# A change to a kernel

A Trainium2 kernel in raw Bass. Each change is traced through the code before it is run; then its result is given, and at the end why.

## The inputs

From the reference program:

~~~python
kernel_name = 'mk_cond_seq_d1_seqx_r4_557c2a'
_drawn_inputs = setup_inputs
def setup_inputs(seed: int=0):
    np.random.seed(seed)
    _w = jnp.asarray
    def _rec_inputs():
        import jax
        import jax.numpy as jnp
        _rk = jax.random.key(seed)
        x = -1.528e-05 + 0.9999 * jax.random.normal(jax.random.fold_in(_rk, 1), (64, 64, 512), jnp.float32)
        _lenS = 64 - jax.random.randint(jax.random.fold_in(_rk, 7), (64,), 0, max(1, 64 // 4) + 1, jnp.int32)
        _lenS2 = 64 - jax.random.randint(jax.random.fold_in(_rk, 8), (64,), 0, max(1, 64 // 4) + 1, jnp.int32)
        itok_B_1_2 = jax.random.randint(jax.random.fold_in(_rk, 11), (64,), 1, 3, jnp.int32)
        return (x, itok_B_1_2)
    x, itok_B_1_2 = _rec_inputs()
    def _L0_cond_setup():
        import jax, jax.numpy as jnp
        import numpy as np
        B, S, H = (8, 512, 512)
        BN = 256
        E = 3
        LN_EPS = 1e-05
        key = jax.random.key(seed)
        ks = jax.random.split(key, 8)
        stream = jax.random.randint(ks[0], (B,), 0, E, dtype=jnp.int32)
        hidden_states = jax.random.normal(ks[1], (B, S, H), dtype=jnp.float32)
        W_down = jax.random.normal(ks[2], (E, H, BN), dtype=jnp.float32) * 0.02
        b_down = jnp.zeros((E, BN), dtype=jnp.float32)
        W_up = jax.random.normal(ks[3], (E, BN, H), dtype=jnp.float32) * 0.02
        b_up = jnp.zeros((E, H), dtype=jnp.float32)
        ln_w = jnp.ones((E, H), dtype=jnp.float32)
        ln_b = jnp.zeros((E, H), dtype=jnp.float32)
        return {'stream': stream, 'hidden_states': hidden_states, 'W_down': W_down, 'b_down': b_down, 'W_up': W_up, 'b_up': b_up, 'ln_w': ln_w, 'ln_b': ln_b}
    _L0_cond_all = _L0_cond_setup()
    _L0_cond_in = {k: v for k, v in _L0_cond_all.items() if k in ('W_down', 'b_down', 'W_up', 'b_up', 'ln_w', 'ln_b')}
    del _L0_cond_all
    return {'x': x, 'itok_B_1_2': itok_B_1_2, 'L0_cond_W_down': _L0_cond_in['W_down'], 'L0_cond_b_down': _L0_cond_in['b_down'], 'L0_cond_W_up': _L0_cond_in['W_up'], 'L0_cond_b_up': _L0_cond_in['b_up'], 'L0_cond_ln_w': _L0_cond_in['ln_w'], 'L0_cond_ln_b': _L0_cond_in['ln_b']}
def setup_inputs(seed=0):
    import zlib
    import numpy as np
    out = dict(_drawn_inputs(seed))
    spreads = {'L0_cond_b_down': (0.0, 0.413),
     'L0_cond_b_up': (0.0, 0.1),
     'L0_cond_ln_w': (1.0, 0.2),
     'L0_cond_ln_b': (0.0, 0.1)}
    factors = {}
    for name, (base, spread) in spreads.items():
        noise = np.random.default_rng([zlib.crc32(name.encode()), seed]).standard_normal(out[name].shape)
        drawn = base * np.exp(spread * noise) if base else spread * noise
        out[name] = jnp.asarray(drawn.astype(out[name].dtype))
    for name, factor in factors.items():
        out[name] = (out[name] * factor).astype(out[name].dtype)
    return out
~~~

## The kernel

This version passes the check below. Lines that stand in the diff are not repeated here, as marked.

~~~python
from contextlib import ExitStack
import concourse.bass as bass
from concourse import mybir
F32 = mybir.dt.float32
F32R = mybir.dt.float32r
I32 = mybir.dt.int32
ALU = mybir.AluOpType
ACT = mybir.ActivationFunctionType
P = 128
LN_EPS = 1e-5
def adapter_program(nc, x, itok, w_down, b_down, w_up, b_up, ln_w, ln_b, out):
    B, S, H = x.shape
    E, _, BN = w_down.shape
    assert 2 * S == P and H % P == 0 and BN % P == 0 and B & (B - 1) == 0
# ... lines 15 to 20 stand in the diff
    assert RANGE * SLOTS < 2 ** 24
    TO_EVEN = 1.5 * 2 ** 24
    LAST = TILES - 2
    FAR = 8
    DEEP = 4
    PAR = 2
    UNROLL = FAR
    STORE_A_LAG = FAR + 8
# ... lines 29 to 35 stand in the diff
        def ps(name, shape, dt=F32):
            return ctx.enter_context(nc.psum_tensor(name, shape, dt))
        def sem(name):
# ... lines 39 to 47 stand in the diff
        batch_col = sb("batch_col", [B, 1])
        wd = sb("wd", [P, E, KH, BN])
        wd_hi = sb("wd_hi", [P, E * KH * BN], F32R)
        wd_lo = sb("wd_lo", [P, E * KH * BN], F32R)
        wu = sb("wu", [P, E, KB, H])
        wu_hi = sb("wu_hi", [P, E * KB * H], F32R)
        wu_lo = sb("wu_lo", [P, E * KB * H], F32R)
        bd_rows = sb("bd_rows", [P, E * BN])
        bu_rows = sb("bu_rows", [P, E * H])
        lnw_rows = sb("lnw_rows", [P, E * H])
# ... lines 58 to 65 stand in the diff
        count = sb("count", [B, E - 1])
        even_count = sb("even_count", [B, E - 1])
        behind = sb("behind", [B, E - 1])
        slots_before = sb("slots_before", [B, E - 1])
        ahead = sb("ahead", [B, 1])
        pos = sb("pos", [B, 1])
        code = sb("code", [B, 1])
        key_col = sb("key_col", [B, 1])
        onehot = sb("onehot", [B, SLOTS])
        zero_row = sb("zero_row", [1, SLOTS])
        key_filled = sb("key_filled", [1, 1 + SLOTS], I32)
        key_f = sb("key_f", [1, 1 + SLOTS])
        slot_batch = sb("slot_batch", [1, SLOTS], I32)
        slot_batch_f = sb("slot_batch_f", [1, SLOTS])
        slot_same = sb("slot_same", [1, SLOTS])
# ... lines 81 to 86 stand in the diff
        xT_lo = sb("xT_lo", [P, PAR, KH * P], F32R)
        hb = sb("hb", [P, PAR, BN])
        g = sb("g", [P, PAR, BN])
        gT_hi = sb("gT_hi", [P, PAR, KB * P], F32R)
        gT_lo = sb("gT_lo", [P, PAR, KB * P], F32R)
        r_stats = sb("r_stats", [P, DEEP, 6])
        r_mv = sb("r_mv", [P, DEEP, 2])
        var_eps = sb("var_eps", [P, DEEP])
        rstd = sb("rstd", [P, DEEP])
        scaled = sb("scaled", [P, DEEP, H])
        normed = sb("normed", [P, PAR, H])
        res = sb("res", [P, FAR, H])
        xT_ps = [ps(f"xT_ps{i}", [P, KH * P]) for i in range(PAR)]
        hg_ps = [ps(f"hg_ps{i}", [P, 2 * BN]) for i in range(PAR)]
        h_ps = [hg[:, 0:BN] for hg in hg_ps]
        gT_ps = [hg[:, BN:2 * BN] for hg in hg_ps]
        y_ps = [ps(f"y_ps{i}", [P, H]) for i in range(YBANKS)]
        key_ps = hg_ps[1]
        bd_banks = [y_ps[E][:], hg_ps[0][:, 0:E * BN - H]]
# ... lines 106 to 118 stand in the diff
        w_hi_ready = sem("w_hi_ready")
        wd_lo_ready = sem("wd_lo_ready")
        wu_lo_ready = sem("wu_lo_ready")
        x_in = [sem(f"x_in{i}") for i in range(FAR)]
        xT_ready = sem("xT_ready")
        xhi_ready = sem("xhi_ready")
        xlo_ready = sem("xlo_ready")
        h_ready = sem("h_ready")
        hb_ready = sem("hb_ready")
        g_ready = sem("g_ready")
        gT_ready = sem("gT_ready")
        ghi_ready = sem("ghi_ready")
        glo_ready = sem("glo_ready")
        y_ready = sem("y_ready")
        xb_ready = sem("xb_ready")
        spread = sem("spread")
        bd_ready = sem("bd_ready")
        bu_ready = sem("bu_ready")
        seeded = sem("seeded")
        stats_ready = sem("stats_ready")
        mv_ready = sem("mv_ready")
        var_ready = sem("var_ready")
        rstd_ready = sem("rstd_ready")
        scaled_ready = sem("scaled_ready")
        normed_ready = sem("normed_ready")
        res_ready = sem("res_ready")
        last_ready = sem("last_ready")
        stored = [sem(f"stored{i}") for i in range(FAR)]
        def ds(start, n):
            return bass.ds(start, n)
        def expert_of(eng, t):
            return nc.values_load(tile_expert[0:1, ds(t, 1)], engines=[eng.engine], min_val=0, max_val=E - 1,
                                  skip_runtime_bounds_check_because="the sort clamps the experts")
        def landed_count(t, c):
            return 32 * (t // FAR + 1) if isinstance(t, int) else t * (32 // FAR) + 32 - (32 // FAR) * (c % FAR)
        def tiles(eng, step, first, last):
            whole = (last + 1 - first) // UNROLL
            with eng.Fori(0, whole) as k:
                for c in range(UNROLL):
                    step(k * UNROLL + (first + c), (first + c) % UNROLL)
            for t in range(first + whole * UNROLL, last + 1):
                step(t, t % UNROLL)
        def from_tile(t, n):
            return not isinstance(t, int) or t >= n
        def exists(t):
            return not isinstance(t, int) or 0 <= t < TILES
        def rows_of(vector, rows):
# ... lines 166 to 174 stand in the diff
                                     wd_hi[:, part].bitcast(F32), ALU.subtract)
        def w_up_low(eng, e):
            part = slice(e * KB * H, (e + 1) * KB * H)
            return eng.tensor_tensor(wu_lo[:, part], wu[:, e, :, :].rearrange("p c n -> p (c n)"),
                                     wu_hi[:, part].bitcast(F32), ALU.subtract)
# ... lines 180 to 187 stand in the diff
            def entries(t, first, n):
                sp.reg_load(io_regs[:n], io_table[0:1, ds(3 * t + first, n)])
                return [sp.snap(reg, min_val=0, max_val=B - 1) for reg in io_regs[:n]]
            def load(t, c, batches):
                if from_tile(t, FAR):
                    sp.wait_ge(xT_ready, t - FAR + 1)
                    sp.wait_ge(xb_ready, t - FAR + 1)
                for half in range(2):
                    batch = x[ds(batches[half], 1), :, :].rearrange("a s h -> (a s) h")
                    sp.dma_start(x_sb[half * S:(half + 1) * S, c % FAR, :], batch).then_inc(x_in[c % FAR], 16)
            def store(t, c, batch):
                if isinstance(t, int) and t >= LAST:
                    sp.wait_ge(last_ready, t - LAST + 1)
                else:
# ... lines 202 to 214 stand in the diff
            for t in range(5, STORE_A_LAG):
                load(t, t, entries(t, 0, 2))
            sp.wait_ge(slots_ready, 3)
            def body(t, c):
                batch_a, batch_b, out_a = entries(t, 0, 3)
                load(t, c, (batch_a, batch_b))
                store(t - STORE_A_LAG, c - STORE_A_LAG, out_a)
            tiles(sp, body, STORE_A_LAG, TILES - 1)
            sp.reg_load(last_regs, slot_store[0:1, SLOTS - 2 * EARLY:SLOTS - 1])
            for t in range(TILES - STORE_A_LAG, TILES - EARLY):
                store(t, t, *entries(t + STORE_A_LAG, 2, 1))
            for i in range(EARLY):
                t = TILES - EARLY + i
                store(t, t, sp.snap(last_regs[2 * i], min_val=0, max_val=B - 1))
            for i in range(FAR):
                sp.wait_ge(stored[i], 32 * len(range(i, TILES, FAR)))
        @block.gpsimd
        def _(pool):
# ... lines 233 to 243 stand in the diff
            pool.affine_select(out=ident[:], in_=ident[:], compare_op=ALU.not_equal, fill=1.0, base=0,
                               pattern=[[-1, P]], channel_multiplier=1).then_inc(const_ready, 1)
            pool.wait_ge(slots_ready, 2)
            def add_bias(t, c):
                e = expert_of(pool, t)
                pool.wait_ge(x_in[c % FAR], landed_count(t, c))
                if from_tile(t, DEEP):
                    pool.wait_ge(seeded, t - DEEP + 1)
                pool.tensor_tensor(xb[:, c % DEEP, :], x_sb[:, c % FAR, :], bu_rows[:, ds(e * H, H)],
                                   ALU.add).then_inc(xb_ready, 1)
            def power(t, c):
                pool.wait_ge(var_ready, t + 1)
                pool.tensor_tensor(rstd[:, c % DEEP:c % DEEP + 1], var_eps[:, c % DEEP:c % DEEP + 1], half_neg[:],
                                   ALU.pow).then_inc(rstd_ready, 1)
            def shift(t, c):
                e = expert_of(pool, t)
                pool.wait_ge(normed_ready, t + 1)
                if from_tile(t, FAR):
                    pool.wait_ge(stored[c % FAR], landed_count(t - FAR, c))
                pool.tensor_tensor(res[:, c % FAR, :], normed[:, c % PAR, :], lnb_rows[:, ds(e * H, H)],
                                   ALU.add).then_inc(res_ready, 1)
            pool.wait_ge(bu_ready, E)
            for t in range(DEEP):
                add_bias(t, t)
            pool.wait_ge(lnb_in, 16)
            def body(t, c):
                if exists(t - 1):
                    shift(t - 1, c - 1)
                power(t, c)
                add_bias(t + DEEP, c + DEEP)
# ... lines 274 to 282 stand in the diff
        @block.scalar
        def _(act):
            act.dma_start(itok_all_i[:], rows_of(itok, B)).then_inc(itok_in, 16)
            for e in range(E):
                load_w_down(act, e)
            act.wait_ge(const_ready, 1)
            act.activation(gelu_junk[:], half_neg[:], ACT.Gelu)
            def place(t):
                return nc.values_load(slot_store[0:1, ds(2 * t + 1, 1)], engines=[act.engine], min_val=0,
                                      max_val=B - 1,
                                      skip_runtime_bounds_check_because="the DMA skips what is beyond B - 1")
            def store(t, c, batch=None):
                if batch is None:
                    batch = place(t)
                if isinstance(t, int) and t >= LAST:
                    act.wait_ge(last_ready, t - LAST + 1)
                else:
                    act.wait_ge(res_ready, t + 1)
                act.dma_start(out[ds(batch, 1), :, :].rearrange("a s h -> (a s) h"), res[S:P, c % FAR, :],
                              bounds_check="skip_entire_dma").then_inc(stored[c % FAR], 16)
            def x_hi(t, c):
                act.wait_ge(xT_ready, t + 1)
                act.copy(xT_hi[:, c % PAR, :], xT_ps[c % PAR][:]).then_inc(xhi_ready, 1)
            def gelu(t, c):
                act.wait_ge(hb_ready, t + 1)
                act.activation(g[:, c % PAR, :], hb[:, c % PAR, :], ACT.Gelu).then_inc(g_ready, 1)
            def g_hi(t, c):
                act.wait_ge(gT_ready, t + 1)
                act.copy(gT_hi[:, c % PAR, :], gT_ps[c % PAR]).then_inc(ghi_ready, 1)
            def seed(t, c):
                act.wait_ge(xb_ready, t + 1)
                if from_tile(t, YBANKS):
                    act.wait_ge(scaled_ready, t - YBANKS + 1)
                act.copy(y_ps[c % YBANKS][:], xb[:, c % DEEP, :]).then_inc(seeded, 1)
            def rescale(t, c):
                act.wait_ge(scaled_ready, t + 1)
                act.wait_ge(rstd_ready, t + 1)
                if from_tile(t, PAR):
                    act.wait_ge(res_ready, t - PAR + 1)
                act.activation(normed[:, c % PAR, :], scaled[:, c % DEEP, :], ACT.Copy,
                               scale=rstd[:, c % DEEP:c % DEEP + 1]).then_inc(normed_ready, 1)
            def wd_high(e):
                act.wait_ge(wd_in[e], 16)
                act.copy(wd_hi[:, e * KH * BN:(e + 1) * KH * BN],
                         wd[:, e, :, :].rearrange("p c n -> p (c n)")).then_inc(w_hi_ready, 1)
            def wu_high(e):
                act.wait_ge(wu_in[e], 16)
                act.copy(wu_hi[:, e * KB * H:(e + 1) * KB * H],
                         wu[:, e, :, :].rearrange("p c n -> p (c n)")).then_inc(w_hi_ready, 1)
            def keep_down_bias(part):
                act.wait_ge(spread, part + 1)
                n = bd_banks[part].shape[1]
                act.copy(bd_rows[:, part * H:part * H + n], bd_banks[part]).then_inc(bd_ready, 1)
# ... lines 336 to 357 stand in the diff
                    g_hi(t - 1, c - 1)
                if from_tile(t, STORE_B_LAG):
                    store(t - STORE_B_LAG, c - STORE_B_LAG)
                gelu(t, c)
                x_hi(t + 2, c + 2)
# ... lines 363 to 372 stand in the diff
            gelu(last - 1, last - 1)
            rescale(last - 4, last - 4)
            store(last - 7, last - 7)
            g_hi(last - 1, last - 1)
            seed(last, last)
            gelu(last, last)
            rescale(last - 3, last - 3)
            store(last - 6, last - 6)
            g_hi(last, last)
            rescale(last - 2, last - 2)
            store(last - 5, last - 5)
            store(last - 4, last - 4)
            store(last - 3, last - 3)
            for t, batch in zip(range(TILES - EARLY, TILES), last_places):
                store(t, t, batch)
        @block.vector
        def _(dve):
            steps = [0]
            def link(ins):
                steps[0] += 1
                ins.then_inc(sorting, 1)
# ... lines 394 to 414 stand in the diff
            dve.tensor_scalar(key_col[:], pos[:], float(RANGE), code[:], ALU.mult, ALU.add)
            dve.tensor_scalar(onehot[:], slot_row[:], pos[:], None, ALU.is_equal).then_inc(key_ready, 1)
            dve.wait_ge(key_ready, 2)
            link(dve.tensor_tensor_scan(key_filled[:, 1:1 + SLOTS], key_ps[0:1, 0:SLOTS], zero_row[:], 0.0,
                                        ALU.max, ALU.max))
# ... lines 420 to 427 stand in the diff
            link(dve.tensor_tensor(slot_same[:], key_f[:, 1:1 + SLOTS], key_f[:, 0:SLOTS], ALU.is_equal))
# ... lines 429 to 443 stand in the diff
                                  ALU.subtract).then_inc(xlo_ready, 1)
            def down_bias(t, c, e=None):
                if e is None:
                    e = expert_of(dve, t)
                dve.wait_ge(h_ready, t + 1)
                dve.tensor_tensor(hb[:, c % PAR, :], h_ps[c % PAR], bd_rows[:, ds(e * BN, BN)],
                                  ALU.add).then_inc(hb_ready, 1)
            def g_lo(t, c):
                dve.wait_ge(ghi_ready, t + 1)
                dve.tensor_tensor(gT_lo[:, c % PAR, :], gT_ps[c % PAR], gT_hi[:, c % PAR, :].bitcast(F32),
                                  ALU.subtract).then_inc(glo_ready, 1)
            def stats(t, c):
                dve.wait_ge(y_ready, t + 1)
                dve.bn_stats(r_stats[:, c % DEEP, :], y_ps[c % YBANKS][:]).then_inc(stats_ready, 1)
            def mean_var(t, c):
                dve.bn_aggr(r_mv[:, c % DEEP, :], r_stats[:, c % DEEP, :]).then_inc(mv_ready, 1)
            def variance(t, c):
                dve.wait_ge(mv_ready, t + 1)
                dve.tensor_scalar(var_eps[:, c % DEEP:c % DEEP + 1], r_mv[:, c % DEEP, 1:2], LN_EPS, None,
                                  ALU.add).then_inc(var_ready, 1)
            def scale(t, c, e=None):
                if e is None:
                    e = expert_of(dve, t)
                if isinstance(t, int) and t == 0:
                    dve.wait_ge(lnw_in, 16)
                dve.wait_ge(mv_ready, t + 1)
                if from_tile(t, DEEP):
                    dve.wait_ge(normed_ready, t - DEEP + 1)
                dve.scalar_tensor_tensor(out=scaled[:, c % DEEP, :], in0=y_ps[c % YBANKS][:],
                                         scalar=r_mv[:, c % DEEP, 0:1], in1=lnw_rows[:, ds(e * H, H)],
                                         op0=ALU.subtract, op1=ALU.mult).then_inc(scaled_ready, 1)
            def shift_last(t, e):
                dve.wait_ge(scaled_ready, t + 1)
                dve.wait_ge(rstd_ready, t + 1)
                dve.wait_ge(stored[t % FAR], landed_count(t - FAR, t))
                dve.scalar_tensor_tensor(out=res[:, t % FAR, :], in0=scaled[:, t % DEEP, :],
                                         scalar=rstd[:, t % DEEP:t % DEEP + 1], in1=lnb_rows[:, ds(e * H, H)],
                                         op0=ALU.mult, op1=ALU.add).then_inc(last_ready, 1)
            def wu_low(e):
                dve.wait_ge(w_hi_ready, E + e + 1)
                w_up_low(dve, e).then_inc(wu_lo_ready, 1)
            x_lo(0, 0)
            wu_low(0)
# ... lines 487 to 497 stand in the diff
                    stats(t - 1, c - 1)
                if exists(t):
                    g_lo(t, c)
                if exists(t - 1):
                    dve.wait_ge(stats_ready, t)
                if exists(t + 1):
                    down_bias(t + 1, c + 1, near[3])
                if exists(t - 1):
                    mean_var(t - 1, c - 1)
                if exists(t - 1):
                    variance(t - 1, c - 1)
                if exists(t + 2):
                    x_lo(t + 2, c + 2)
                if exists(t - 1):
                    scale(t - 1, c - 1, near[1])
# ... lines 513 to 518 stand in the diff
            g_lo(last, last)
            dve.wait_ge(stats_ready, last)
            mean_var(last - 1, last - 1)
            variance(last - 1, last - 1)
            scale(last - 1, last - 1, e_last[1])
            stats(last, last)
# ... lines 525 to 564 stand in the diff
                        mm = pe.matmul(h, x_half[:, c % PAR, k * P:(k + 1) * P], w_half[:, ds(w0 + k * BN, BN)],
                                       start=(w_half is wd_hi and x_half is xT_hi and k == 0),
                                       stop=(x_half is xT_lo and k == KH - 1))
                mm.then_inc(h_ready, 1)
            def transpose_g(t, c):
                pe.wait_ge(g_ready, t + 1)
                for k in range(KB):
                    mm = pe.transpose(gT_ps[c % PAR][:, k * P:(k + 1) * P], g[:, c % PAR, k * P:(k + 1) * P], ident[:])
                mm.then_inc(gT_ready, 1)
            def up(t, c, e):
# ... lines 575 to 584 stand in the diff
                    for k in range(KB):
                        mm = pe.matmul(y_ps[c % YBANKS][:], g_half[:, c % PAR, k * P:(k + 1) * P],
                                       w_half[:, ds(w0 + k * H, H)], start=False,
                                       stop=(n == 2 and k == KB - 1), skip_group_check=True)
# ... lines 589 to 596 stand in the diff
            e0, e1 = experts_from(0)
            transpose_g(0, 0)
            down(1, 1, e1)
            transpose_x(2, 2)
            up(0, 0, e0)
            transpose_x(3, 3)
            def body(t, c):
                e_up, e_down = experts_from(t)
                transpose_g(t, c)
                down(t + 1, c + 1, e_down)
                if exists(t + 3):
                    transpose_x(t + 3, c + 3)
                up(t, c, e_up)
            body(1, 1)
# ... lines 611 to 617 stand in the diff
        'L0_cond_ln_b']
def kernel(**inputs):
    import numpy as _np
    import concourse.bacc as _bacc
    from concourse import mybir as _mybir
    from concourse.bass_utils import run_bass_kernel_spmd as _run
    nc = _bacc.Bacc("TRN2", target_bir_lowering=False, num_devices=1)
    arrays, args = {}, []
    for name in _INS:
        a = _np.ascontiguousarray(inputs[name])
        arrays[f"in_{name}_dram"] = a
        args.append(nc.dram_tensor(f"in_{name}_dram", a.shape, _mybir.dt.from_np(a.dtype), kind="ExternalInput").ap())
    shape = inputs['x'].shape
    args.append(nc.dram_tensor("out_dram", shape, _mybir.dt.float32, kind="ExternalOutput").ap())
    adapter_program(nc, *args)
    r = _run(nc, [arrays], core_ids=[0])
    return r.results[0]["out_dram"]
~~~

## The check

Each version is built for the chip and then run in the instruction-level simulator with its race detector on. The run must end, and the outputs must be finite and agree with the reference within bounds. A version can fail by a data race, a semaphore race, a deadlock, NaN or inf, wrong values, a read of memory that it has not written, or a refusal by the build. The simulator fills memory that was never written with NaN and refuses most reads of bytes that still belong to an earlier tile. The race detector takes semaphore waits and drains, with what follows from them, as order. Queue order serves between TensorE's matmuls and transposes, except in the row-tile case below; on another engine it does not order a compute instruction's write after an earlier compute instruction's read, whatever the distance. It also counts as data races, when nothing orders them, two engines on one PSUM bank and 32-partition quadrant, reads included; two matmuls from different row tiles of one tiling mode into one bank and quadrant; and two Pool instructions in which different Q7 cores both read or both write the same 16 partitions, the cores being counted from each operand's start partition. A wait on an engine's compute instruction covers its earlier compute instructions. Most reads of SBUF or PSUM bytes last written under another tensor's name are refused, padding included.

## Change 1, to the kernel above

~~~diff
--- before.py
+++ after.py
@@ -15,6 +15,7 @@
     assert E == 3
     KH = H // P
     KB = BN // P
+    B_ROWS = E + E * H // BN
     TILES = (B + E - 1) // 2
     SLOTS = 2 * TILES
     RANGE = 1 << (E * B - 1).bit_length()
@@ -29,7 +30,7 @@
     STORE_B_LAG = 6
     YBANKS = 4
     EARLY = 3
-    WARM_UPS_AFTER = 5
+    WARM_UPS_BEFORE, WARM_UPS_AFTER = 3, 1
     with ExitStack() as ctx:
         def sb(name, shape, dt=F32):
             return ctx.enter_context(nc.sbuf_tensor(name, shape, dt))
@@ -39,9 +40,11 @@
             return ctx.enter_context(nc.semaphore(name))
         ident = sb("ident", [P, P])
         half_neg = sb("half_neg", [P, 1])
-        ones_row = sb("ones_row", [1, P])
-        bd_flat = sb("bd_flat", [1, E * BN])
-        bu_flat = sb("bu_flat", [1, E * H])
+        top_row = sb("top_row", [1, E], I32)
+        biases = sb("biases", [B_ROWS, BN])
+        biases_hi = sb("biases_hi", [B_ROWS, BN], F32R)
+        biases_lo = sb("biases_lo", [B_ROWS, BN], F32R)
+        pick = sb("pick", [B_ROWS, B_ROWS, P], F32R)
         gelu_junk = sb("gelu_junk", [P, 1])
         before = sb("before", [B, B])
         slot_row = sb("slot_row", [B, SLOTS])
@@ -58,8 +61,8 @@
         lnb_rows = sb("lnb_rows", [P, E * H])
         itok_all_i = sb("itok_all_i", [B, B], I32)
         itok_all = sb("itok_all", [B, B])
+        itok_own_i = sb("itok_own_i", [B, 1], I32)
         itok_own = sb("itok_own", [B, 1])
-        own_only = sb("own_only", [B, B])
         same_before = sb("same_before", [B, B])
         rank = sb("rank", [B, 1])
         of_expert = sb("of_expert", [B, E - 1, B])
@@ -81,6 +84,7 @@
         slot_store = sb("slot_store", [1, SLOTS], I32)
         io_table = sb("io_table", [1, 3 * (TILES + STORE_A_LAG)], I32)
         tile_expert = sb("tile_expert", [1, TILES], I32)
+        up_down = sb("up_down", [1, 2 * TILES], I32)
         x_sb = sb("x_sb", [P, FAR, H])
         xb = sb("xb", [P, DEEP, H])
         xT_hi = sb("xT_hi", [P, PAR, KH * P], F32R)
@@ -106,13 +110,14 @@
         itok_in = sem("itok_in")
         wd_in = [sem(f"wd_in{e}") for e in range(E)]
         wu_in = [sem(f"wu_in{e}") for e in range(E)]
-        bd_in = sem("bd_in")
-        bu_in = sem("bu_in")
+        biases_in = sem("biases_in")
         lnw_in = sem("lnw_in")
         lnb_in = sem("lnb_in")
         const_raw = sem("const_raw")
         const_ready = sem("const_ready")
-        ones_ready = sem("ones_ready")
+        pick_ready = sem("pick_ready")
+        biases_hi_ready = sem("biases_hi_ready")
+        biases_lo_ready = sem("biases_lo_ready")
         sorting = sem("sorting")
         key_ready = sem("key_ready")
         slots_ready = sem("slots_ready")
@@ -166,9 +171,10 @@
             flat = vector if len(vector.shape) == 1 else vector.rearrange("e n -> (e n)")
             return flat.rearrange("(a n) -> a n", a=1).broadcast_to([rows, flat.shape[0]])
         def load_w_down(eng, e):
-            eng.dma_start(wd[:, e, :, :], w_down[e].rearrange("(c p) n -> p c n", p=P)).then_inc(wd_in[e], 16)
-        def load_w_up(eng, e):
-            eng.dma_start(wu[:, e, :, :], w_up[e].rearrange("(c p) n -> p c n", p=P)).then_inc(wu_in[e], 16)
+            eng.dma_start(wd[:, e, :, :], w_down[e].rearrange("(p c) n -> p c n", p=P)).then_inc(wd_in[e], 16)
+        def load_w_up(eng, slot, e):
+            eng.dma_start(wu[:, slot, :, :], w_up[ds(e, 1), :, :].rearrange("a (c p) n -> p (a c) n", p=P)).then_inc(
+                wu_in[slot], 16)
         def w_down_low(eng, e):
             part = slice(e * KH * BN, (e + 1) * KH * BN)
             return eng.tensor_tensor(wd_lo[:, part], wd[:, e, :, :].rearrange("p c n -> p (c n)"),
@@ -180,8 +186,9 @@
         block = ctx.enter_context(nc.Block())
         @block.sync
         def _(sp):
-            sp.dma_start(bd_flat[:], rows_of(b_down, 1)).then_inc(bd_in, 16)
-            sp.dma_start(bu_flat[:], rows_of(b_up, 1)).then_inc(bu_in, 16)
+            sp.dma_start(itok_own_i[:], itok.rearrange("(p a) -> p a", a=1)).then_inc(itok_in, 16)
+            sp.dma_start(biases[0:E, :], b_down).then_inc(biases_in, 16)
+            sp.dma_start(biases[E:B_ROWS, :], b_up.rearrange("e (a n) -> (e a) n", n=BN)).then_inc(biases_in, 16)
             sp.wait_ge(slots_ready, 1)
             last_regs = [sp.alloc_register(f"last{i}") for i in range(2 * EARLY - 1)]
             io_regs = [sp.alloc_register(f"io{i}") for i in range(3)]
@@ -202,13 +209,16 @@
                     sp.wait_ge(res_ready, t + 1)
                 sp.dma_start(out[ds(batch, 1), :, :].rearrange("a s h -> (a s) h"), res[0:S, c % FAR, :],
                              bounds_check="skip_entire_dma").then_inc(stored[c % FAR], 16)
+            def entries_and_expert(t):
+                sp.reg_load(io_regs, io_table[0:1, ds(3 * t, 3)])
+                return ([sp.snap(reg, min_val=0, max_val=B - 1) for reg in io_regs[:2]],
+                        sp.snap(io_regs[2], min_val=0, max_val=E - t))
             load(0, 0, entries(0, 0, 2))
-            load_w_up(sp, 0)
-            load_w_up(sp, 1)
-            load(1, 1, entries(1, 0, 2))
-            load_w_up(sp, 2)
-            load(2, 2, entries(2, 0, 2))
-            load(3, 3, entries(3, 0, 2))
+            sp.wait_ge(slots_ready, 2)
+            for t in range(1, E + 1):
+                batches, e = entries_and_expert(t)
+                load_w_up(sp, t - 1, e + (t - 1))
+                load(t, t, batches)
             sp.dma_start(lnw_rows[:], rows_of(ln_w, P)).then_inc(lnw_in, 16)
             load(4, 4, entries(4, 0, 2))
             sp.dma_start(lnb_rows[:], rows_of(ln_b, P)).then_inc(lnb_in, 16)
@@ -233,11 +243,11 @@
             pool.memset(ident[:], 0.0).then_inc(const_raw, 1)
             pool.memset(before[:], 0.0).then_inc(const_raw, 1)
             pool.memset(half_neg[:], -0.5).then_inc(const_ready, 1)
-            pool.memset(ones_row[:], 1.0).then_inc(ones_ready, 1)
             pool.iota(slot_row[:], pattern=[[1, SLOTS]], base=0, channel_multiplier=0,
                       allow_small_or_imprecise_dtypes=True).then_inc(const_ready, 1)
             pool.iota(batch_col[:], pattern=[[0, 1]], base=0, channel_multiplier=1,
                       allow_small_or_imprecise_dtypes=True).then_inc(const_ready, 1)
+            pool.iota(top_row[:], pattern=[[-1, E]], base=E - 1, channel_multiplier=0).then_inc(const_ready, 1)
             pool.wait_ge(const_raw, 2)
             pool.affine_select(out=before[:], in_=before[:], compare_op=ALU.is_ge, fill=1.0, base=0,
                                pattern=[[1, B]], channel_multiplier=-1).then_inc(const_ready, 1)
@@ -274,9 +284,10 @@
             for t in range(FAR + 1):
                 body(t, t)
             tiles(pool, body, FAR + 1, TILES - 1 - DEEP)
-            for t in range(TILES - DEEP, LAST):
-                shift(t - 1, t - 1)
-                power(t, t)
+            shift(LAST - 3, LAST - 3)
+            power(LAST - 2, LAST - 2)
+            shift(LAST - 2, LAST - 2)
+            power(LAST - 1, LAST - 1)
             power(LAST, LAST)
             shift(LAST - 1, LAST - 1)
             power(LAST + 1, LAST + 1)
@@ -336,22 +347,26 @@
             def keep_up_bias(e):
                 act.wait_ge(spread, len(bd_banks) + e + 1)
                 act.copy(bu_rows[:, e * H:(e + 1) * H], y_ps[e][:]).then_inc(bu_ready, 1)
-            wd_high(0)
-            wd_high(1)
-            keep_down_bias(0)
-            keep_down_bias(1)
-            wd_high(2)
+            act.wait_ge(const_ready, 6)
+            act.copy(pick[:], ident[0:B_ROWS, 0:B_ROWS].unsqueeze(2).broadcast_to([B_ROWS, B_ROWS, P])).then_inc(
+                pick_ready, 1)
+            act.wait_ge(biases_in, 32)
+            act.copy(biases_hi[:], biases[:]).then_inc(biases_hi_ready, 1)
+            for e in range(E):
+                wd_high(e)
+            for part in range(len(bd_banks)):
+                keep_down_bias(part)
             for e in range(E):
                 keep_up_bias(e)
             x_hi(0, 0)
             wu_high(0)
             x_hi(1, 1)
+            gelu(0, 0)
             wu_high(1)
-            gelu(0, 0)
-            wu_high(2)
             g_hi(0, 0)
             seed(0, 0)
             x_hi(2, 2)
+            wu_high(2)
             def body(t, c):
                 seed(t, c)
                 if from_tile(t, 2):
@@ -363,10 +378,10 @@
                 if from_tile(t, 3):
                     rescale(t - 3, c - 3)
             act.wait_ge(slots_ready, 3)
-            last_places = [place(t) for t in range(TILES - EARLY, TILES)]
             for t in range(1, STORE_B_LAG + 2):
                 body(t, t)
             tiles(act, body, STORE_B_LAG + 2, TILES - 3)
+            last_places = [place(t) for t in range(TILES - EARLY, TILES)]
             last = TILES - 1
             g_hi(last - 2, last - 2)
             seed(last - 1, last - 1)
@@ -394,21 +409,19 @@
                 dve.wait_ge(sorting, steps[0])
             dve.memset(key_filled[0:1, 0:1], -1)
             dve.memset(zero_row[:], 0.0)
-            dve.wait_ge(const_ready, 5)
-            dve.wait_ge(itok_in, 16)
+            dve.wait_ge(const_ready, 6)
+            dve.wait_ge(itok_in, 32)
+            dve.tensor_scalar(itok_own[:], itok_own_i[:], 0.0, float(E - 1), ALU.max, ALU.min)
             link(dve.tensor_scalar(itok_all[:], itok_all_i[:], 0.0, float(E - 1), ALU.max, ALU.min))
-            link(dve.scalar_tensor_tensor(out=own_only[:], in0=itok_all[:], scalar=1.0, in1=ident[0:B, 0:B],
-                                          op0=ALU.mult, op1=ALU.mult, accum_out=itok_own[:]))
-            dve.scalar_tensor_tensor(out=same_before[:], in0=itok_all[:], scalar=itok_own[:], in1=before[:],
-                                     op0=ALU.is_equal, op1=ALU.mult, accum_out=rank[:])
+            for e in range(E - 1):
+                dve.tensor_scalar(of_expert[:, e, :], itok_all[:], float(e), None, ALU.is_equal, ALU.add,
+                                  accum_out=count[:, e:e + 1])
             for e in range(E - 1):
                 dve.tensor_scalar(behind[:, e:e + 1], itok_own[:], float(e + 1), None, ALU.is_ge)
-            for e in range(E - 1):
-                last = dve.tensor_scalar(of_expert[:, e, :], itok_all[:], float(e), None, ALU.is_equal, ALU.add,
-                                         accum_out=count[:, e:e + 1])
-            link(last)
+            dve.tensor_scalar(code[:], itok_own[:], float(B), batch_col[:], ALU.mult, ALU.add)
+            link(dve.scalar_tensor_tensor(out=same_before[:], in0=itok_all[:], scalar=itok_own[:], in1=before[:],
+                                          op0=ALU.is_equal, op1=ALU.mult, accum_out=rank[:]))
             link(dve.tensor_scalar(even_count[:], count[:], 0.5, TO_EVEN, ALU.add, ALU.add))
-            dve.tensor_scalar(code[:], itok_own[:], float(B), batch_col[:], ALU.mult, ALU.add)
             link(dve.scalar_tensor_tensor(out=slots_before[:], in0=even_count[:], scalar=-TO_EVEN, in1=behind[:],
                                           op0=ALU.add, op1=ALU.mult, accum_out=ahead[:]))
             link(dve.tensor_tensor(pos[:], rank[:], ahead[:], ALU.add))
@@ -420,8 +433,14 @@
             io_view = io_table[:].rearrange("p (t n) -> p t n", n=3)
             dve.tensor_scalar(io_view[:, 0:TILES, 0:2], key_filled[:, 1:1 + SLOTS].rearrange("p (t n) -> p t n", n=2),
                               B - 1, None, ALU.bitwise_and).then_inc(slots_ready, 1)
-            dve.tensor_scalar(tile_expert[:], key_filled[:, 1:1 + SLOTS:2], B.bit_length() - 1, RANGE // B - 1,
-                              ALU.logical_shift_right, ALU.bitwise_and).then_inc(slots_ready, 1)
+            first_expert = tile_expert[:, 0:1].broadcast_to([1, E])
+            link(dve.tensor_scalar(tile_expert[:], key_filled[:, 1:1 + SLOTS:2], B.bit_length() - 1, RANGE // B - 1,
+                                   ALU.logical_shift_right, ALU.bitwise_and))
+            dve.tensor_tensor(io_view[:, 1:1 + E, 2], first_expert, top_row[:], ALU.min)
+            pair_view = up_down[:].rearrange("p (t n) -> p t n", n=2)
+            dve.tensor_tensor(pair_view[:, :, 0], tile_expert[:], tile_expert[:, 0:1].broadcast_to([1, TILES]),
+                              ALU.subtract)
+            dve.tensor_copy(pair_view[:, 0:TILES - 1, 1], tile_expert[:, 1:TILES]).then_inc(slots_ready, 1)
             dve.tensor_copy(key_f[:], key_filled[:])
             link(dve.tensor_scalar(slot_batch[:], key_filled[:, 1:1 + SLOTS], B - 1, None, ALU.bitwise_and))
             link(dve.tensor_copy(slot_batch_f[:], slot_batch[:]))
@@ -429,15 +448,17 @@
             link(dve.scalar_tensor_tensor(out=slot_store[:], in0=slot_same[:], scalar=float(B), in1=slot_batch_f[:],
                                      op0=ALU.mult, op1=ALU.add))
             dve.tensor_copy(io_view[:, STORE_A_LAG:, 2], slot_store[:, 0:SLOTS:2]).then_inc(slots_ready, 1)
-            dve.wait_ge(slots_ready, 3)
-            e_last = [expert_of(dve, TILES - 1 - i) for i in range(EARLY)]
             near_regs = [dve.alloc_register(f"near{i}") for i in range(4)]
             def experts_near(t):
                 dve.reg_load(near_regs, tile_expert[0:1, ds(t - 2, 4)])
                 return [dve.snap(reg, min_val=0, max_val=E - 1) for reg in near_regs]
+            dve.wait_ge(biases_hi_ready, 1)
+            dve.tensor_tensor(biases_lo[:], biases[:], biases_hi[:].bitcast(F32), ALU.subtract).then_inc(
+                biases_lo_ready, 1)
             for e in range(E):
                 dve.wait_ge(w_hi_ready, e + 1)
                 w_down_low(dve, e).then_inc(wd_lo_ready, 1)
+            dve.wait_ge(slots_ready, 2)
             def x_lo(t, c):
                 dve.wait_ge(xhi_ready, t + 1)
                 dve.tensor_tensor(xT_lo[:, c % PAR, :], xT_ps[c % PAR][:], xT_hi[:, c % PAR, :].bitcast(F32),
@@ -487,11 +508,11 @@
             dve.wait_ge(bd_ready, len(bd_banks))
             down_bias(0, 0)
             x_lo(1, 1)
+            g_lo(0, 0)
             wu_low(1)
-            g_lo(0, 0)
-            wu_low(2)
             down_bias(1, 1)
             x_lo(2, 2)
+            wu_low(2)
             def body(t, c):
                 near = experts_near(t) if from_tile(t, 2) and exists(t + 1) else [None] * 4
                 if exists(t - 1):
@@ -513,6 +534,7 @@
             for t in range(1, 6):
                 body(t, t % UNROLL)
             tiles(dve, body, 6, TILES - 3)
+            e_last = [expert_of(dve, TILES - 1 - i) for i in range(2)]
             body(TILES - 2, TILES - 2)
             last = TILES - 1
             stats(last - 1, last - 1)
@@ -525,40 +547,49 @@
             dve.wait_ge(stats_ready, last + 1)
             mean_var(last, last)
             variance(last, last)
+            scale(last, last, e_last[0])
             shift_last(last - 1, e_last[1])
-            scale(last, last, e_last[0])
             shift_last(last, e_last[0])
         @block.tensor
         def _(pe):
             pe.wait_ge(key_ready, 1)
             pe.matmul(key_ps[0:1, 0:SLOTS], key_col[:], onehot[:], start=True, stop=True).then_inc(key_ready, 1)
-            def warm_up(times):
+            def warm_up(times, bank):
                 for _ in range(times):
-                    pe.matmul(h_ps[1][:, 0:P], ident[:], ident[:], start=True, stop=True)
-            def spread_row(bank, row):
-                pe.matmul(bank, ones_row[:], row, start=True, stop=True).then_inc(spread, 1)
-            pe.wait_ge(ones_ready, 1)
-            pe.wait_ge(bd_in, 16)
-            spread_row(bd_banks[0], bd_flat[0:1, 0:H])
-            spread_row(bd_banks[1], bd_flat[0:1, H:E * BN])
-            pe.wait_ge(bu_in, 16)
+                    pe.matmul(bank[:, 0:P], ident[:], ident[:], start=True, stop=True)
+            def spread_row(bank, n, row):
+                for part in (biases_hi, biases_lo):
+                    mm = pe.matmul(bank[:, n * BN:(n + 1) * BN], pick[:, row, :], part[:],
+                                   start=(n == 0 and part is biases_hi), stop=(part is biases_lo), skip_group_check=True)
+                return mm
+            warm_up(WARM_UPS_BEFORE, xT_ps[1])
+            pe.wait_ge(pick_ready, 1)
+            pe.wait_ge(biases_lo_ready, 1)
+            spread_row(bd_banks[0], 0, 0)
+            spread_row(bd_banks[0], 1, 1).then_inc(spread, 1)
+            spread_row(bd_banks[1], 0, 2).then_inc(spread, 1)
             for e in range(E):
-                spread_row(y_ps[e][:], bu_flat[0:1, e * H:(e + 1) * H])
+                spread_row(y_ps[e], 0, E + 2 * e)
+                spread_row(y_ps[e], 1, E + 2 * e + 1).then_inc(spread, 1)
             expert_regs = [pe.alloc_register(f"expert{i}") for i in range(2)]
             def experts_from(t):
-                pe.reg_load(expert_regs, tile_expert[0:1, ds(t, 2)])
+                pe.reg_load(expert_regs, up_down[0:1, ds(2 * t, 2)])
                 return [pe.snap(reg, min_val=0, max_val=E - 1) for reg in expert_regs]
+            def up_slot(t):
+                pe.reg_load(expert_regs[:1], up_down[0:1, ds(2 * t, 1)])
+                return pe.snap(expert_regs[0], min_val=0, max_val=E - 1)
             def transpose_x(t, c):
                 pe.wait_ge(x_in[c % FAR], landed_count(t, c))
                 for k in range(KH):
-                    chunk = slice(k * P, (k + 1) * P)
-                    mm = pe.transpose(xT_ps[c % PAR][:, chunk], x_sb[:, c % FAR, chunk], ident[:])
+                    mm = pe.transpose(xT_ps[c % PAR][:, k * P:(k + 1) * P], x_sb[:, c % FAR, k::KH], ident[:])
                 mm.then_inc(xT_ready, 1)
             def down(t, c, e):
                 w0 = e * (KH * BN)
                 pe.wait_ge(xhi_ready, t + 1)
                 h = h_ps[c % PAR]
                 for x_half, w_half in ((xT_hi, wd_hi), (xT_hi, wd_lo), (xT_lo, wd_hi)):
+                    if isinstance(t, int) and t == 0 and w_half is wd_lo:
+                        pe.wait_ge(wd_lo_ready, E)
                     if x_half is xT_lo:
                         pe.wait_ge(xlo_ready, t + 1)
                     for k in range(KH):
@@ -575,10 +606,14 @@
                 w0 = e * (KB * H)
                 pe.wait_ge(ghi_ready, t + 1)
                 if isinstance(t, int) and t == 0:
+                    pe.wait_ge(w_hi_ready, E + 1)
+                if isinstance(t, int) and t == 1:
                     pe.wait_ge(w_hi_ready, 2 * E)
                 pe.wait_ge(seeded, t + 1)
                 for n, (g_half, w_half) in enumerate(((gT_hi, wu_hi), (gT_hi, wu_lo), (gT_lo, wu_hi))):
                     if isinstance(t, int) and t == 0 and n == 1:
+                        pe.wait_ge(wu_lo_ready, 1)
+                    if isinstance(t, int) and t == 1 and n == 1:
                         pe.wait_ge(wu_lo_ready, E)
                     if g_half is gT_lo:
                         pe.wait_ge(glo_ready, t + 1)
@@ -589,8 +624,8 @@
                 mm.then_inc(y_ready, 1)
             pe.wait_ge(slots_ready, 2)
             transpose_x(0, 0)
-            warm_up(WARM_UPS_AFTER)
-            pe.wait_ge(wd_lo_ready, E)
+            warm_up(WARM_UPS_AFTER, hg_ps[1])
+            pe.wait_ge(w_hi_ready, E)
             pe.wait_ge(bd_ready, len(bd_banks))
             down(0, 0, expert_of(pe, 0))
             transpose_x(1, 1)
@@ -611,7 +646,7 @@
             tiles(pe, body, 2, TILES - 4)
             body(TILES - 3, TILES - 3)
             body(TILES - 2, TILES - 2)
-            e_up = expert_of(pe, TILES - 1)
+            e_up = up_slot(TILES - 1)
             transpose_g(TILES - 1, TILES - 1)
             up(TILES - 1, TILES - 1, e_up)
 _INS = ['x', 'itok_B_1_2', 'L0_cond_W_down', 'L0_cond_b_down', 'L0_cond_W_up', 'L0_cond_b_up', 'L0_cond_ln_w',
~~~

### Trace

1. Hunks, in order.
 - Constants: `B_ROWS = E + E * H // BN`, which is 3 + 6 = 9; warm-ups split into 3 and 1.
 - SBUF: `ones_row`, `bd_flat`, `bu_flat`, `own_only` leave; `top_row`, `biases`, `biases_hi`, `biases_lo`, `pick`, `itok_own_i`, `up_down` arrive.
 - Semaphores: `biases_in`, `pick_ready`, `biases_hi_ready`, `biases_lo_ready` replace `bd_in`, `bu_in`, `ones_ready`.
 - Loads: `w_down` is split `(p c)`; `w_up` goes to a slot with a register expert.
 - SP: new loads, a `slots_ready` 2 wait, `entries_and_expert`.
 - Pool: `top_row` iota; an unrolled tail.
 - ACT: `pick`, `biases_hi`, start-up order, `last_places` later.
 - DVE: sort order, `up_down`, `io_table` column 2, `biases_lo`, start-up order, tail order.
 - PE: bias spread by `pick`, strided x transpose, finer weight waits, slot-relative `up`.

2. Constants: B = 64, S = 64, H = 512, BN = 256, KH = 4, KB = 2, TILES = 33, SLOTS = 66, LAST = 31. SBUF per partition: removed 512 + 3072 + 6144 + 256 = 9984 bytes; added 3 x 1024 + 4608 plus a few hundred. Space shrinks.

3. Sort inputs. `itok_in` now gets 16 from ACT and 16 from SP, and the wait is 32, the full sum, so both have landed. `const_ready` has six increments: `half_neg`, `slot_row`, `batch_col`, `top_row`, `before`, `ident`; DVE and ACT wait for 6. ACT's earlier wait for 1 needs `half_neg`, still the first increment on the Pool queue.

4. Is `itok_own` read too early? It is written just before the linked `itok_all`; the wait of `link` covers it. `count`, `behind`, `code`, `rank` are covered by the link on `same_before` before `even_count`, `slots_before`, `pos` and `key_col` read them. `of_expert`, `same_before` and `code` keep their formulas. Closed.

5. Slot arithmetic. `top_row` is 2, 1, 0. `io_view[:, 1:4, 2]` = min(first, 2 - s) for slot s = 0, 1, 2, and SP adds s: min(first + s, 2). With first = 1 the slots hold experts 1, 2, 2. `up_down` column 0 is `tile_expert` minus the first, thus 0 or 1: slot 1 holds expert 2. With first = 0 they hold 0, 1, 2. Bounds `max_val=E - t` are 2, 1, 0, which fit. Keys are sorted by position, experts ascend, so no negative difference arises.

6. `up_down` element 65 is never written. `experts_from(31)` reads 62 and 63; `up_slot(32)` reads only 64. Nothing reads 65. Column 1 at t is `tile_expert[t + 1]`, the absolute expert for `down(t + 1)`, whose weights `wd` stay absolute. `up` uses the slot only for `wu_hi` and `wu_lo`; biases and layer-norm rows use `expert_of`, absolute. Consistent.

7. Do SP reads of `io_table` race the DVE writes? After `slots_ready` 1 SP reads words 0 and 1; DVE then writes words 5, 8, 11. Rows 1 to 3 are read after `slots_ready` 2, whose increment follows those writes on DVE. Later DVE writes words 50 and up, while SP, before `slots_ready` 3, reads at most word 46. No overlap.

8. Does `tile_expert` settle before use? It is linked before `first_expert` is read. On PE and Pool the wait is `slots_ready` 2. DVE waits 2 before the first `expert_of`. The dropped DVE wait for 3 guarded `slot_store`, which DVE reads only in the linked chain. ACT still waits 3 before any `place`, including the moved `last_places`.

9. Bias spread. `biases` rows: 0-2 `b_down`, row 3 + 2e + a is half a of `b_up`. `biases_in` 32 covers both DMAs. `pick[k, r, m]` = ident[k, r], so `pick[:, row, :]` transposed times `biases_hi` gives that row on 128 partitions; K is 9 on both operands, N is 256, both F32R. hi plus lo restores the bias closely.

10. Written bits. In `y_ps[e]` the n = 0 hi matmul has `start`, which per the Trainium skill's PSUM page clears the bits of the whole 2 KiB bank. Its lo adds. The n = 1 hi has `start=False` and finds clear bits, so it overwrites; lo adds. All 512 columns end with bits set, in `y_ps[0..2]` and, through `bd_banks[0]`, `y_ps[3]`. That matters because `seed` writes by ACT and `up` uses `start=False`; the bits must be set to add. They are. `bd_banks[1]` is one half of `hg_ps[0]` and starts afresh with row 2.

11. `spread` counts: 1 and 2 for the down banks, 3, 4, 5 for `y_ps`. `keep_down_bias` waits 1, 2; `keep_up_bias` 3, 4, 5. Each increment sits on the last spread matmul of its bank, so ACT's read of a bank follows PE's spread writes there. `seed` over `y_ps` follows `xb_ready`, which follows `bu_ready` 3, so the ACT read is ordered before the ACT write. `down(0)` into `hg_ps[0]` waits `bd_ready` 2.

12. Warm-ups. Three go into `xT_ps[1]` after `key_ready` 1, which DVE gives after `const_ready` 6, so `ident` exists. No other engine touches that bank until `transpose_x(1)`, on the same PE queue. The later one goes to `hg_ps[1]`, where DVE read `key_ps`; PE waits `slots_ready` 2 first, after that read.

13. Start-up cycle? PE waits `pick_ready` and `biases_lo_ready`. ACT gives `pick` and `biases_hi` before any wait on `spread`; DVE needs only `key_ready` 2, already issued by PE, then `biases_hi_ready`. `wd_high` needs only its DMAs, issued at ACT's start. No cycle. SP waits `slots_ready` 2 from DVE, which needs nothing SP has not issued.

14. First tiles. PE: transpose 0, `down(0)`, transpose 1, `transpose_g(0)`, `down(1)`, transpose 2, `up(0)`, transpose 3, body 1. ACT: `x_hi(0)`, `wu_high(0)`, `x_hi(1)`, `gelu(0)`, `wu_high(1)`, `g_hi(0)`, `seed(0)`, `x_hi(2)`, `wu_high(2)`. DVE: `x_lo(0)`, `wu_low(0)` at `w_hi_ready` 4, `down_bias(0)`, `x_lo(1)`, `g_lo(0)`, `wu_low(1)` at 5, `down_bias(1)`, `x_lo(2)`, `wu_low(2)` at 6. `up(0)` needs `ghi` 1, `w_hi_ready` 4, `seeded` 1, `wu_lo_ready` 1, `glo` 1; all come earlier. `x_hi(2)` needs transpose 2, issued after `down(1)`, which needs `xlo_ready` 2, before `wu_low(1)`. All advance.

15. Are the weaker weight waits enough? Tile 0 always uses slot 0, so `w_hi_ready` 4 and `wu_lo_ready` 1 suffice. `up(1)` waits 6 and 3. `down(0)` waits `w_hi_ready` 3 before it and `wd_lo_ready` 3 before the `wd_lo` pass; later tiles follow in PE order.

16. Buffer reuse: transpose 2 over `xT_ps[0]` follows `xlo_ready` 1, awaited in `down(0)`; `x_hi(2)` over `xT_hi[0]` follows transpose 2, hence `down(0)`. `down(2)` into `hg_ps[0]` follows `glo_ready` 1, awaited in `up(0)`.

17. Layout: `wd[p, c]` holds row 4p + c; `x_sb[:, c % FAR, k::KH]` transposed puts feature 4p + k on partition p. They match. `w_up` keeps `(c p)`, matching unstrided `g` chunks.

18. Tails. Pool: old range(29, 31) gave shift 28, power 29, shift 29, power 30; the new lines are the same. DVE: `scale(32)` waits `normed_ready` 29, from `rescale(28)`, which needs nothing from `shift_last`. `shift_last(31)` reads `scaled[3]`, while `scale(32)` writes `scaled[0]`. `e_last` now has two entries; only 0 and 1 are used.

19. Forecast: the riskiest new access is the two-group fill of `y_ps` banks, since `up` later adds onto an ACT seed; `start=(n == 0 and part is biases_hi)` closes it. The slot mapping closes with min(first, 2 - s) + s. No fault was found, so a pass is expected, with a small remainder for builder limits on new operands.

Verdict before the run: it passes the check (chance of passing: 88 in 100).

### Result

The version passed the check. It also gave the right result on a Trainium2 chip.

## Why change 1 passed

A near version failed with a data race:

~~~text
PsumBankConflict: PSUM bank conflict (core 0): DVE READ(hg_ps1) and the earlier PE WRITE(hg_ps1) both use PSUM bank 3, partitions 0-31, and nothing orders them: the earlier instruction is PE instruction #4 and engine DVE is only synchronized with PE instructions through #1.
Prior Instruction I-3020 :  PE Matmult out=[dt.float32@hg_ps1_set:[[512, 128], [1, 128]]] in=[dt.float32@ident_set:[[128, 128], [1, 128]], dt.float32@ident_set:[[128, 128], [1, 128]]] start_tensor_calc=True stop_tensor_calc=True tile_size=(128, 128) tile_position=(0, 0) 
[cut]
~~~

From that version to this one:

~~~diff
--- before.py
+++ after.py
@@ -555,7 +555,7 @@
             pe.wait_ge(key_ready, 1)
             pe.matmul(key_ps[0:1, 0:SLOTS], key_col[:], onehot[:], start=True, stop=True).then_inc(key_ready, 1)
-            def warm_up(times):
+            def warm_up(times, bank):
                 for _ in range(times):
-                    pe.matmul(h_ps[1][:, 0:P], ident[:], ident[:], start=True, stop=True)
+                    pe.matmul(bank[:, 0:P], ident[:], ident[:], start=True, stop=True)
             def spread_row(bank, n, row):
                 for part in (biases_hi, biases_lo):
@@ -563,5 +563,5 @@
                                    start=(n == 0 and part is biases_hi), stop=(part is biases_lo), skip_group_check=True)
                 return mm
-            warm_up(WARM_UPS_BEFORE)
+            warm_up(WARM_UPS_BEFORE, xT_ps[1])
             pe.wait_ge(pick_ready, 1)
             pe.wait_ge(biases_lo_ready, 1)
@@ -625,5 +625,5 @@
             pe.wait_ge(slots_ready, 2)
             transpose_x(0, 0)
-            warm_up(WARM_UPS_AFTER)
+            warm_up(WARM_UPS_AFTER, hg_ps[1])
             pe.wait_ge(w_hi_ready, E)
             pe.wait_ge(bd_ready, len(bd_banks))
~~~

The easiest place to break was `warm_up(WARM_UPS_BEFORE, xT_ps[1])`. Those matmuls sit right after the key matmul into `key_ps = hg_ps[1]`, while DVE's `tensor_tensor_scan` still has to read `key_ps[0:1, 0:SLOTS]`. Passing `xT_ps[1]` keeps PE out of that bank. No other engine touches `xT_ps[1]` before `transpose_x(1, 1)` fills it.

The near version shows what the argument prevents. Its `warm_up` wrote `h_ps[1][:, 0:P]`, the first columns of `hg_ps[1]`. The message sets DVE READ(hg_ps1) against PE instruction #4, with DVE synchronized only through #1. By position, #1 is likely the key matmul, which gives `key_ready` 2, and #4 likely the third early warm-up.

The rule comes from the message: two engines on one PSUM bank and partitions 0-31 with no order. The Trainium skill's PSUM page also says such an overlap raises `PSUM_COLLISION`, reads included. The warm-up columns cover the 66 key columns too, so keys could be overwritten.

The kernel before the change kept the same matmul safe: it warmed up only after `pe.wait_ge(slots_ready, 2)`, which follows the scan.

The trace in hindsight. The forecast was right. Step 12 decided it: it puts the three early warm-ups in `xT_ps[1]` and holds the later one in `hg_ps[1]` behind `slots_ready` 2, after DVE's scan. The last step ranked the `y_ps` fill as riskiest, whereas the near version failed at the warm-up bank; both were closed. Recounted, two steps hold a false detail that changes no outcome. Step 8 says the dropped DVE wait for 3 guarded `slot_store`; it stood before `e_last`, whose `expert_of` reads `tile_expert`, and the new wait for 2 covers that. Step 6 says that the bias and layer-norm rows use `expert_of`; most DVE tiles take the index from `experts_near`, which reads the same absolute `tile_expert`.

Step 18's claim that only `e_last` entries 0 and 1 are used can be read off the page, since the DVE tail lines left out of the kernel stand in the diff. The pass settles the builder limits on new operands and the start-up order in the simulator. The chip run gave the right result too.

To carry over. When throwaway matmuls are moved earlier in the PE queue, check which tensor aliases their PSUM bank and whether another engine's read of it is ordered before them by a semaphore; otherwise give them a bank that no other engine uses yet.
